# A change to a kernel

A Trainium2 kernel in Tile. Each change is traced through the code before it is run; then its result is given, and at the end why.

## The inputs

From the reference program:

~~~python
kernel_name = 'mk_seq_postln_d1_jaxref_r4_fa05a4'
~~~

The reference program's inputs, by name, type and shape:

~~~text
L0_attn_x: float32 [8, 1024, 256]
L0_attn_Wq: float32 [256, 256]
L0_attn_bq: float32 [256]
L0_attn_Wk: float32 [256, 256]
L0_attn_bk: float32 [256]
L0_attn_Wv: float32 [256, 256]
L0_attn_bv: float32 [256]
L0_attn_Wo: float32 [256, 256]
L0_attn_bo: float32 [256]
L0_ffn_router_w0: float32 [256, 32]
L0_ffn_wg0: float32 [32, 256, 128]
L0_ffn_wu0: float32 [32, 256, 128]
L0_ffn_wd0: float32 [32, 128, 256]
L0_ffn_router_w1: float32 [256, 32]
L0_ffn_wg1: float32 [32, 256, 128]
L0_ffn_wu1: float32 [32, 256, 128]
L0_ffn_wd1: float32 [32, 128, 256]
~~~

## The kernel

This version passes the check below. Parts that the changes do not touch are left out, as marked.

~~~python
from collections import defaultdict
from contextlib import ExitStack, nullcontext
import numpy as np
import concourse.bass as bass
import concourse.tile as tile
from concourse import mybir
from concourse.bass import ds, ts
from concourse.masks import make_identity
from concourse._compat import with_exitstack
F32 = mybir.dt.float32
BF16 = mybir.dt.bfloat16
I32 = mybir.dt.int32
U32 = mybir.dt.uint32
AF = mybir.ActivationFunctionType
ALU = mybir.AluOpType
AX = mybir.AxisListType
P = 128
B, L, D = 8, 1024, 256
H, DH = 16, 16
E, HID, TOPK = 32, 128, 2
NG = H // 4
NTB = L // P
NT = B * NTB
NU = B * NG
CAP = B * L
BLK = 128
NBLK = B * L * TOPK // BLK + E
NOWHERE = 1 << 22
EPS = 1e-5
SPU = 2 * NTB
SPB = NG * SPU
LEAD = 4
KQ = 96
QPARTS = (0, 1, 2, 0, 1, 0)
KPARTS = (0, 0, 0, 1, 1, 2)
def bc(ap, axis, n):
    ap = ap.unsqueeze(axis)
    shape = list(ap.shape)
    shape[axis] = n
    return ap.to_broadcast(shape)
@with_exitstack
def postln_attn_moe_kernel(ctx: ExitStack, tc: tile.TileContext, x, Wq, bq, Wk, bk, Wv, bv, Wo, bo,
                           rw0, wg0, wu0, wd0, rw1, wg1, wu1, wd1, rope, out):
    nc = tc.nc
    PSUM = bass.MemoryType.PSUM
    const = ctx.enter_context(tc.tile_pool(name="const", bufs=1))
    dram = ctx.enter_context(tc.tile_pool(name="dram", bufs=1, space=bass.MemoryType.DRAM))
    xs = [dram.tile([E * CAP, D], F32, name=f"xs{g}") for g in range(2)]
    md = [dram.tile([E * CAP, 2], F32, name=f"md{g}") for g in range(2)]
    yk = [dram.tile([2 * B * L + NBLK * BLK, D], F32, name=f"yk{g}") for g in range(2)]
    yd = dram.tile([B * L, D], F32, name="yd")
    qd = [dram.tile([H, 6, DH // 2, 2 * L], BF16, name=f"qd{i}") for i in range(2)]
    kd = [dram.tile([H, 6, DH // 2, 2 * L], BF16, name=f"kd{i}") for i in range(2)]
    avd = [dram.tile([H, 32, L], F32, name=f"avd{i}") for i in range(2)]
    rzd = [dram.tile([P, 64], F32, name=f"rzd{i}") for i in range(2)]
    xv = x.rearrange("b l d -> (b l) d").rearrange("(t p) d -> p t d", p=P)
    ydv = yd.rearrange("(t p) d -> p t d", p=P)
    order = tc.keep_in_program_order
    def load(dst, src):
        return order(nc.sync.dma_start(dst, src))
    ident = const.tile([P, P], F32, name="ident")
    make_identity(nc, ident)
    epsc = const.tile([P, 1], F32, name="epsc")
    nc.vector.memset(epsc, EPS)
    iota_e = const.tile([P, E], F32, name="iota_e")
    nc.gpsimd.iota(iota_e, pattern=[[1, E]], base=0, channel_multiplier=0,
                   allow_small_or_imprecise_dtypes=True)
    iota_p = const.tile([P, 1], F32, name="iota_p")
    nc.gpsimd.iota(iota_p, pattern=[[1, 1]], base=0, channel_multiplier=1,
                   allow_small_or_imprecise_dtypes=True)
    count = const.tile([P, 2 * E], F32, name="count")
    nc.vector.memset(count, 0.0)
    attn, after = ExitStack(), ExitStack()
    wpool = attn.enter_context(tc.tile_pool(name="wpool", bufs=1))
    cs = wpool.tile([P, 2, L], F32, name="cs")
    wqT = wpool.tile([P, 2, 2, P], F32, name="wqT")
    wkT = wpool.tile([P, 2, 2, P], F32, name="wkT")
    wvT = wpool.tile([P, 2, D], F32, name="wvT")
    bqc = wpool.tile([P, 2], F32, name="bqc")
    bkc = wpool.tile([P, 2], F32, name="bkc")
    identb = wpool.tile([P, P], BF16, name="identb")
    nc.vector.tensor_copy(identb, ident)
    vt = [wpool.tile([P, NTB, H, DH + 1], F32, name=f"vt{i}") for i in range(2)]
    qs = [wpool.tile([KQ + 3, 4, L], BF16, name=f"qs{i}") for i in range(3)]
    ks = [wpool.tile([KQ + 3, 4, L], BF16, name=f"ks{i}") for i in range(3)]
    def right(name, bufs):
        return after.enter_context(tc.tile_pool(name=name, bufs=bufs, side="right"))
    t1, t2, w4 = right("t1", 1), right("t2", 2), right("w4", 3)
    woT = t1.tile([P, 2, D], F32, name="woT")
    wr = t1.tile([P, 2, 2 * E], F32, name="wr")
    bob = t1.tile([P, D], F32, name="bob")
    zero = t1.tile([P, D], F32, name="zero")
    nowhere = t1.tile([P, E, 2], F32, name="nowhere")
    onesb = t1.tile([P, P], BF16, name="onesb")
    nc.vector.memset(onesb, 1.0)
    before = t1.tile([P, P], BF16, name="before")
    nc.gpsimd.memset(before, 1.0)
    nc.gpsimd.affine_select(out=before, in_=before, compare_op=ALU.is_gt, fill=0.0, base=0,
                            pattern=[[1, P]], channel_multiplier=-1)
    iota_t = t1.tile([P, NT], F32, name="iota_t")
    nc.gpsimd.iota(iota_t, pattern=[[2 * P, NT]], base=0, channel_multiplier=2,
                   allow_small_or_imprecise_dtypes=True)
    iota_k = t1.tile([P, 2], F32, name="iota_k")
    nc.gpsimd.iota(iota_k, pattern=[[1, 2]], base=0, channel_multiplier=0,
                   allow_small_or_imprecise_dtypes=True)
    p2 = after.enter_context(tc.tile_pool(name="p2", bufs=2, space=PSUM))
    p1 = attn.enter_context(tc.tile_pool(name="p1", bufs=3, space=PSUM))
    pa = attn.enter_context(tc.tile_pool(name="pa", bufs=1, space=PSUM))
    w8 = attn.enter_context(tc.tile_pool(name="w8", bufs=4))
    def ps2(name):
        return p2.tile([P, 2, 512], F32, tag="p2", name=name)
    def wide(name):
        return w8.tile([P, 2, L], F32, tag="w8", name=name)
    xin = {}
    def load_x(b):
        xin[b] = w8.tile([P, NTB, D], F32, tag="w8", name=f"xin{b}")
        load(xin[b], xv[:, ts(b, NTB), :])
    av = pa.tile([P, 512], F32, name="av")
    nc.vector.memset(av, 0.0)
    with tc.tile_pool(name="wload", bufs=1) as wl:
        wn = {}
        for name in "kqvo":
            wn[name] = wl.tile([P, 2, D], F32, name=f"w{name}")
# ... lines 124 to 126 left out
        load_x(0)
        for v, dst in ((bk, bkc), (bq, bqc)):
            for a in range(2):
                nc.scalar.dma_start(dst[:, a : a + 1], v.rearrange("(h a i) -> a h i", a=2, i=DH // 2)[a])
        load(cs, rope)
        for name in "vo":
            load(wn[name], w[name].rearrange("(c p) i -> p c i", p=P))
        bvc = wl.tile([P, 2], F32, name="bvc")
        load(bvc, bv.rearrange("(c p) -> p c", p=P))
        bo1 = wl.tile([P, D], F32, name="bo1")
        load(bo1, bo.partition_broadcast(P))
        for g, r in enumerate((rw0, rw1)):
            load(wr[:, :, ts(g, E)], r.rearrange("(c p) e -> p c e", p=P))
        for name, dst in (("k", wkT), ("q", wqT), ("v", wvT), ("o", woT)):
            ps = ps2(f"wT{name}")
            for ic in range(2):
                for oc in range(2):
                    nc.tensor.transpose(ps[:, ic, ts(oc, P)], wn[name][:, oc, ts(ic, P)], ident)
            for ic in range(2):
                if name in "qk":
                    for a in range(2):
                        nc.vector.tensor_copy(
                            dst[:, ic, a, :].rearrange("p (h i) -> p h i", h=H),
                            ps[:, ic, 0:D].rearrange("p (h a i) -> p h a i", a=2, i=DH // 2)[:, :, a, :])
                else:
                    nc.vector.tensor_copy(dst[:, ic, :], ps[:, ic, 0:D])
        bvr = wl.tile([P, 2, P], F32, name="bvr")
        nc.vector.memset(bvr, 1.0)
        for c in range(2):
            nc.vector.tensor_scalar_mul(bvr[:, c, :], bvr[:, c, :], bvc[:, c : c + 1])
        ps = ps2("psbo")
        for c in range(2):
            nc.tensor.matmul(ps[:, 0, 0:D], bvr[:, c, :], woT[:, c, :], start=(c == 0), stop=(c == 1))
        nc.vector.tensor_tensor(bob, bo1, ps[:, 0, 0:D], ALU.add)
    for i in range(3):
        nc.gpsimd.memset(ks[i][KQ : KQ + 3, :, :], 1.0)
    for v in vt:
        nc.gpsimd.memset(v[:, :, :, DH:], 1.0)
    nc.gpsimd.memset(zero, 0.0)
    nc.gpsimd.memset(nowhere[:, :, 0], float(NOWHERE))
    nc.gpsimd.memset(nowhere[:, :, 1], 0.0)
    a1 = attn.enter_context(tc.tile_pool(name="a1", bufs=1))
    a2 = attn.enter_context(tc.tile_pool(name="a2", bufs=2))
    a3 = attn.enter_context(tc.tile_pool(name="a3", bufs=3))
    ptp = attn.enter_context(tc.tile_pool(name="ptp", bufs=4))
    def zeros(g, q):
        def first(a):
            return a.rearrange("(e n) d -> n e d", e=E)[0:P]
        load(first(xs[g])[:, ts(q, 8), :], bc(zero, 1, 8))
        if q == 0:
            load(first(md[g]), nowhere)
    xT, raw, tmp = {}, {}, {}
    def make_xT(b, half):
        if half == 0:
            xT[b] = wide(f"xT{b}")
        ps = ps2(f"psx{b}_{half}")
        for t in range(4):
            for ic in range(2):
                nc.tensor.transpose(ps[:, ic, ts(t, P)], xin[b][:, half * 4 + t, ts(ic, P)], ident)
        nc.scalar.copy(xT[b][:, :, ts(half, 512)], ps)
    def project_qk(b, op, half):
        if half == 0:
            raw[b, op] = wide(f"raw{b}_{op}")
        ps = ps2(f"psqk{b}_{op}_{half}")
        w, bias = ((wqT, bqc), (wkT, bkc))[op]
        for a in range(2):
            for ic in range(2):
                nc.tensor.matmul(ps[:, a, :], w[:, ic, a, :], xT[b][:, ic, ts(half, 512)],
                                 start=(ic == 0), stop=(ic == 1))
        for a in range(2):
            nc.scalar.activation(raw[b, op][:, a, ts(half, 512)], ps[:, a, :], AF.Identity,
                                 bias=bias[:, a : a + 1])
    def rotate(b, op, eng):
        r = raw.pop((b, op))
        t = wide(f"rt{b}_{op}")
        cos, sin = cs[:, 0, :], cs[:, 1, :]
        for a in range(2):
            eng.tensor_tensor(t[:, a, :], r[:, a, :], sin, ALU.mult)
        for a in range(2):
            eng.tensor_tensor(r[:, a, :], r[:, a, :], cos, ALU.mult)
        eng.tensor_tensor(r[:, 0, :], r[:, 0, :], t[:, 1, :], ALU.subtract)
        eng.tensor_tensor(r[:, 1, :], r[:, 1, :], t[:, 0, :], ALU.add)
        h, m, l = raw[b, op] = [ptp.tile([P, 2, L], BF16, tag="pt", name=f"pt{b}_{op}_{i}") for i in range(3)]
        eng.tensor_copy(h, r)
        eng.tensor_tensor(r, r, h, ALU.subtract)
        eng.tensor_copy(m, r)
        eng.tensor_tensor(l, r, m, ALU.subtract)
    def store_parts(b, op, heads):
        pt = raw[b, op]
        dst, parts = ((qd, QPARTS), (kd, KPARTS))[op]
        rows = ds(heads.start * 8, len(heads) * 8)
        for i in sorted(range(6), key=lambda i: parts[i]):
            load(dst[b % 2][heads.start : heads.stop, i], pt[parts[i]][rows].rearrange("p a t -> p (a t)"))
    def load_stack(u, op):
        b, g = divmod(u, NG)
        src, dst = ((qd, qs), (kd, ks))[op]
        load(dst[u % 3][0:KQ], src[b % 2][ts(g, 4)].rearrange("h b i (a t) -> (b i a) h t", a=2))
    def project_v(b, half):
        ps = ps2(f"psv{b}_{half}")
        v4 = ps.rearrange("p a (c d) -> p (a c) d", d=D)
        for t in range(4):
            for ic in range(2):
                nc.tensor.matmul(v4[:, t, :], xT[b][:, ic, ts(half * 4 + t, P)], wvT[:, ic, :],
                                 start=(ic == 0), stop=(ic == 1))
        nc.scalar.copy(vt[b % 2][:, ts(half, 4), :, 0:DH], v4.rearrange("p t (h i) -> p t h i", h=H))
    negm, negp = {}, {}
    def max_tile(m):
        v, k = divmod(m, 2 * NTB)
        u, half = divmod(v, 2)
        t, j = divmod(k, 4)
        if k == 0:
            negm[v] = a2.tile([P, NTB // 2, 4], F32, tag="negm", name=f"negm{v}")
        ps = ps2(f"psm{v}_{k}")
        for c in range(2):
            nc.tensor.matmul(ps[:, c, :], qs[u % 3][0:KQ, j, ds(half * 512 + t * P, P)],
                             ks[u % 3][0:KQ, j, ts(c, 512)], start=True, stop=True)
        nc.vector.tensor_reduce(negm[v][:, t, j : j + 1], ps.rearrange("p a n -> p (a n)"), AX.X,
                                ALU.max, negate=True)
    def max_split(v):
        n = negm.pop(v)
        negp[v] = pt = a2.tile([P, NTB // 2, 3, 4], BF16, tag="negp", name=f"negp{v}")
        nc.vector.tensor_copy(pt[:, :, 0, :], n)
        nc.vector.tensor_tensor(n, n, pt[:, :, 0, :], ALU.subtract)
        nc.vector.tensor_copy(pt[:, :, 1, :], n)
        nc.vector.tensor_tensor(pt[:, :, 2, :], n, pt[:, :, 1, :], ALU.subtract)
    def max_turn(v):
        u, half = divmod(v, 2)
        pt = negp.pop(v)
        ps = p2.tile([P, L], BF16, tag="p2", name=f"psn{v}")
        for t in range(NTB // 2):
            nc.tensor.transpose(ps[0:12, ts(t, P)], pt[:, t].rearrange("p s j -> p (s j)"), identb)
        nm = a2.tile([12, 512], BF16, tag="nm", name=f"nm{v}")
        nc.scalar.copy(nm, ps[0:12, 0:512])
        load(qs[u % 3][KQ : KQ + 3, :, ts(half, 512)], nm)
    es = {}
    def score(u, s, j):
        half, c = divmod(s, NTB)
        if j == 0:
            es[u, s] = a3.tile([P, 4, 512], F32, tag="es", name=f"es{u}_{s}")
        ps = p1.tile([P, 512], F32, tag="p1", name=f"pss{u}_{s}_{j}")
        nc.tensor.matmul(ps, ks[u % 3][:, j, ts(c, P)], qs[u % 3][:, j, ts(half, 512)],
                         start=True, stop=True)
        nc.scalar.activation(es[u, s][:, j, :], ps, AF.Exp, scale=DH ** -0.5)
    def values(u, s):
        half, c = divmod(s, NTB)
        b, g = divmod(u, NG)
        e = es.pop((u, s))
        for j in range(4):
            nc.tensor.matmul(av[ds(32 * j, DH + 1), :], vt[b % 2][:, c, 4 * g + j, :], e[:, j, :],
                             start=(c == 0), stop=(c == NTB - 1))
        if c == NTB - 1:
            ev = a2.tile([P, 512], F32, tag="ev", name=f"ev{u}_{half}")
            nc.scalar.copy(ev, av)
            load(avd[b % 2][ts(g, 4), :, ts(half, 512)], ev)
    def layernorm_stats(pool, rows, n, name):
        st = pool.tile([P, n, 6], F32, tag="bst", name=f"bst{name}")
        mv = pool.tile([P, n, 2], F32, tag="mv", name=f"mv{name}")
        for i in range(n):
            nc.vector.bn_stats(st[:, i, :], rows[:, i, :])
            nc.vector.bn_aggr(mv[:, i, :], st[:, i, :])
        nc.scalar.activation(mv[:, :, 1], mv[:, :, 1], AF.Sqrt, bias=epsc)
        nc.vector.reciprocal(mv[:, :, 1], mv[:, :, 1])
        return mv
    NH = NTB // 2
    S = 2 * NH
    class Tail:
        def __init__(self, b, half):
            self.b, self.half = b, half
            self.nm = f"{b}_{half}"
            self.tiles = ds(b * NTB + half * NH, NH)
            self.slots = ts(half, S)
        def load_rows(self):
            self.rows = t2.tile([P, NH, D], F32, tag="rows", name=f"rows{self.nm}")
            load(self.rows, xv[:, self.tiles, :])
        def add_bo(self):
            nc.gpsimd.tensor_tensor(self.rows, self.rows, bc(bob, 1, NH), ALU.add)
        def sums(self):
            src = avd[self.b % 2][:, :, ts(self.half, 512)]
            self.z = t1.tile([P, 64], F32, tag="z", name=f"z{self.nm}")
            load(self.z, src[:, DH, :].rearrange("h (t n) -> h t n", n=64))
            self.at = w4.tile([P, 2, 512], F32, tag="w4", name=f"at{self.nm}")
            for c in range(2):
                load(self.at[:, c, :], src[ts(c, 8), 0:DH, :])
        def inverse(self):
            rz = rzd[self.half]
            nc.vector.reciprocal(self.z, self.z)
            load(rz, self.z)
            self.rz = w4.tile([P, 2, 512], F32, tag="w4", name=f"rz{self.nm}")
            for c in range(2):
                load(self.rz[:, c, :], bc(rz.rearrange("(h t) n -> h (t n)", h=H)[ts(c, 8)], 1, DH))
        def scale(self):
            nc.vector.tensor_tensor(self.at, self.at, self.rz, ALU.mult)
        def out_proj(self, t):
            ps = ps2(f"pso{self.nm}_{t}")
            for i in range(2):
                for c in range(2):
                    nc.tensor.matmul(ps[:, i, 0:D], self.at[:, c, ts(t + i, P)], woT[:, c, :],
                                     start=(c == 0), stop=(c == 1))
            r = self.rows[:, t : t + 2, :]
            nc.vector.tensor_tensor(r, ps[:, :, 0:D], r, ALU.add)
        def stats(self):
            self.mv = layernorm_stats(t2, self.rows, NH, f"a{self.nm}")
        def norm(self):
            for i in range(NH):
                nc.vector.tensor_scalar(self.rows[:, i, :], self.rows[:, i, :], self.mv[:, i, 0:1],
                                        self.mv[:, i, 1:2], op0=ALU.subtract, op1=ALU.mult)
        def keep(self):
            load(ydv[:, self.tiles, :], self.rows)
        def logits(self):
            ps = ps2(f"pst{self.nm}")
            for t in range(NH):
                for ic in range(2):
                    nc.tensor.transpose(ps[:, ic, ts(t, P)], self.rows[:, t, ts(ic, P)], ident)
            self.yT = yT = w4.tile([P, 2, 512], F32, tag="w4", name=f"yT{self.nm}")
            nc.scalar.copy(yT, ps)
        def logits_b(self):
            self.lg = t1.tile([P, NH, 2 * E], F32, tag="lg", name=f"lg{self.nm}")
            pl = ps2(f"psl{self.nm}")
            for t in range(NH):
                for ic in range(2):
                    nc.tensor.matmul(pl[:, 0, ts(t, 2 * E)], self.yT[:, ic, ts(t, P)], wr[:, ic, :],
                                     start=(ic == 0), stop=(ic == 1))
            nc.scalar.copy(self.lg.rearrange("p t e -> p (t e)"), pl[:, 0, 0 : NH * 2 * E])
        def softmax(self):
            lg = self.lg.rearrange("p t (g e) -> p (t g) e", g=2)
            m = t1.tile([P, S], F32, tag="rm", name=f"rm{self.nm}")
            nc.vector.tensor_reduce(m, lg, AX.X, ALU.max)
            nc.vector.tensor_tensor(lg, lg, bc(m, 2, E), ALU.subtract)
            nc.scalar.activation(lg, lg, AF.Exp)
            nc.vector.tensor_reduce(m, lg, AX.X, ALU.add)
            nc.vector.reciprocal(m, m)
            nc.vector.tensor_tensor(lg, lg, bc(m, 2, E), ALU.mult)
        def top(self):
            self.m8 = t1.tile([P, S, 8], F32, tag="m8", name=f"m8{self.nm}")
            self.i8 = t1.tile([P, S, 8], U32, tag="i8", name=f"i8{self.nm}")
            lg = self.lg.rearrange("p t (g e) -> p (t g) e", g=2)
            for s in range(S):
                nc.vector.max(self.m8[:, s, :], lg[:, s, :])
                nc.vector.max_index(self.i8[:, s, :], self.m8[:, s, :], lg[:, s, :])
        def chosen(self):
            i8 = self.i8[:, :, 0:2].rearrange("p (t g) k -> p t g k", g=2)
            m8 = self.m8[:, :, 0:2].rearrange("p (t g) k -> p t g k", g=2)
            self.ix = ix = t1.tile([P, NH, 2, 2], F32, tag="ix", name=f"ix{self.nm}")
            nc.vector.tensor_copy(ix, i8)
            self.mt = mt = t2.tile([P, NH, 2, 2, 2], F32, tag="mt", name=f"mt{self.nm}")
# ... lines 372 to 375 left out
            self.oh = oh = t1.tile([P, NH, 2, 2, E], F32, tag="oh", name=f"oh{self.nm}")
# ... lines 377 to 379 left out
        def ranks_a(self):
            oh = self.oh.rearrange("p t g k e -> p (t g) k e")
            self.c = c = t1.tile([P, NH, 2 * E], BF16, tag="rc", name=f"rc{self.nm}")
            self.cum = cum = t1.tile([P, NH + 1, 2 * E], BF16, tag="rcum", name=f"rcum{self.nm}")
            nc.vector.tensor_tensor(c.rearrange("p t (g e) -> p (t g) e", g=2), oh[:, :, 0, :], oh[:, :, 1, :],
                                    ALU.add)
            nc.vector.memset(cum[:, 0, :], 0.0)
            for t in range(NH):
                nc.vector.tensor_tensor(cum[:, t + 1, :], cum[:, t, :], c[:, t, :], ALU.add)
        def ranks_b(self):
# ... lines 390 to 397 left out
            r = t1.tile([P, NH, 2 * E], F32, tag="rr", name=f"rr{self.nm}")
# ... lines 399 to 403 left out
            rk = t1.tile([P, NH * 4], F32, tag="rk", name=f"rk{self.nm}")
            nc.vector.tensor_reduce(rk, oh.rearrange("p t g k e -> p (t g k) e"), AX.X, ALU.add)
            self.spos = t2.tile([P, NH * 4], I32, tag="spos", name=f"spos{self.nm}")
            nc.vector.scalar_tensor_tensor(self.spos, self.ix.rearrange("p t g k -> p (t g k)"), float(CAP),
                                           rk, op0=ALU.mult, op1=ALU.add)
        def scatter(self, t, g, dst, src, name):
            for k in range(2):
                s = (t * 2 + g) * 2 + k
                sca = order(nc.gpsimd.indirect_dma_start(
                    out=dst[g][:, :],
                    out_offset=bass.IndirectOffsetOnAxis(ap=self.spos[:, s : s + 1], axis=0),
                    in_=src(k), in_offset=None))
                tc.declare_no_dep(sca.ins, group=f"{name}{g}", reason="each row has a slot of its own")
                tc.add_to_no_dep_group(f"{name}{g}", sca.ins)
        def scatter_rows(self, t, g):
            self.scatter(t, g, xs, lambda k: self.rows[:, t, :], "rows")
        def scatter_meta(self, t, g):
            self.scatter(t, g, md, lambda k: self.mt[:, t, g, k, :], "meta")
        def tasks(self):
# ... lines 423 to 426 left out
            yield 4, self.scale
            yield 5, lambda: self.out_proj(0)
            yield 7, lambda: self.out_proj(2)
            yield 9, self.stats
            yield 10, self.norm
# ... lines 432 to 439 left out
            for g in range(2):
                wait = 8 * g + (1000 * g if self.b == B - 1 else 0)
                for t in range(NH):
                    yield 22 + 2 * t + wait, lambda t=t, g=g: self.scatter_rows(t, g)
                for t in range(NH):
                    yield 39 + 2 * t + wait, lambda t=t, g=g: self.scatter_meta(t, g)
    todo = defaultdict(list)
    def at(step, task):
        todo[step].append(task)
    for b in range(1, B):
        s0 = SPB * (b - 1) - 8
        at(s0 - 4, lambda b=b: load_x(b))
        for half in range(2):
            at(s0 + half, lambda b=b, h=half: make_xT(b, h))
            for op in range(2):
                at(s0 + 2 + 4 * op + 2 * half, lambda b=b, o=op, h=half: project_qk(b, o, h))
            at(SPB * (b - 1) + 2 + 2 * half, lambda b=b, h=half: project_v(b, h))
        for op in range(2):
            at(s0 + 6 + 6 * op, lambda b=b, o=op: rotate(b, o, nc.gpsimd))
            at(s0 + 20 + 14 * op, lambda b=b, o=op: store_parts(b, o, range(H)))
    for u in range(2, NU):
        for op in range(2):
            at(SPU * (u - 2), lambda u=u, o=op: load_stack(u, o))
    for v in range(2 * NU):
        at(NTB * v - LEAD, lambda v=v: max_split(v))
        at(NTB * v - LEAD + 1, lambda v=v: max_turn(v))
    for b in range(B):
        for half in range(2):
            for s, task in Tail(b, half).tasks():
                at(SPB * (b + 1) - NTB * (1 - half) + 1 + s, task)
    def run(step):
        for task in todo.pop(step, []):
            task()
    for half in range(2):
        make_xT(0, half)
    for op in (1, 0):
        for half in range(2):
            project_qk(0, op, half)
    for op in (1, 0):
        rotate(0, op, nc.vector)
        store_parts(0, op, range(4))
        load_stack(0, op)
        store_parts(0, op, range(4, H))
    for op in (1, 0):
        load_stack(1, op)
    for half in range(2):
        project_v(0, half)
    for i in range(8):
        g, q = divmod(i, 4)
        at(8 * i, lambda g=g, q=q: zeros(g, q))
    NS = SPU * NU
    for step in range(-NTB - LEAD, NS + 1):
        m = 2 * (step + NTB + LEAD)
        more = m < 4 * NTB * NU
        u, s = divmod(step, SPU)
        live = 0 <= step < NS
        if live:
            score(u, s, 0)
# ... lines 498 to 503 left out
        if more:
            max_tile(m + 1)
        if step >= 1:
            values(*divmod(step - 1, SPU))
        run(step)
    attn.close()
    weights = ((wg0, wu0, wd0), (wg1, wu1, wd1))
    def load_experts(pool, g):
        wgu = pool.tile([P, E, 2, 2, HID], F32, name=f"wgu{g}")
        wdn = pool.tile([P, E, D], F32, name=f"wdn{g}")
        def part(q, i):
            es = ts(q, 2)
            if i == 2:
                load(wdn[:, es, :], weights[g][2][es].rearrange("e p f -> p e f"))
            else:
                load(wgu[:, es, i].rearrange("p e j f -> p e (j f)"),
                     weights[g][i][es].rearrange("e (p j) f -> p e (j f)", j=2))
        return (wgu, wdn), [lambda q=q, i=i: part(q, i) for q in range(E // 2) for i in range(3)]
    kp = ctx.enter_context(tc.tile_pool(name="kp", bufs=1))
    far = kp.tile([P, 1], F32, name="far")
    nc.vector.memset(far, float(NOWHERE))
    m2 = ctx.enter_context(tc.tile_pool(name="m2", bufs=2))
    m3 = ctx.enter_context(tc.tile_pool(name="m3", bufs=3))
    m4 = ctx.enter_context(tc.tile_pool(name="m4", bufs=4))
    m8 = ctx.enter_context(tc.tile_pool(name="m8", bufs=9))
    ex0, dpx = ExitStack(), ExitStack()
    wts = [None, None]
    wts[0], parts = load_experts(ex0.enter_context(tc.tile_pool(name="we0", bufs=1)), 0)
    dp = dpx.enter_context(tc.tile_pool(name="dp", bufs=1))
    d2 = dpx.enter_context(tc.tile_pool(name="d2", bufs=2))
    for i, part in enumerate(parts):
        at(NS + 5 + i // 4, part)
    for step in sorted(todo):
        run(step)
    def small(shape, name, dt=F32):
        return dp.tile(shape, dt, name=name)
    def keep(shape, name, dt=F32):
        return kp.tile(shape, dt, name=name)
# ... lines 542 to 547 left out
    ends, step = nb, 1
# ... lines 549 to 552 left out
        ends, step = nxt, 2 * step
# ... lines 554 to 557 left out
    NC = -(-NBLK // P)
    blk = small([P, 3, 2, NC], "blk")
    for g in range(2):
        for c in range(NC):
            o = d2.tile([P, E], F32, tag="bo", name=f"bo{g}_{c}")
            o2 = d2.tile([P, E], F32, tag="bo2", name=f"bo2{g}_{c}")
            v = d2.tile([P, 4], F32, tag="bv", name=f"bv{g}_{c}")
# ... lines 565 to 576 left out
            nc.vector.tensor_tensor(v[:, 3:4], v[:, 0:1], v[:, 2:3], ALU.min)
            nc.vector.tensor_tensor(ov, v[:, 0:1], v[:, 3:4], ALU.subtract)
            nc.vector.scalar_tensor_tensor(r0, e, float(CAP), v[:, 3:4], op0=ALU.mult, op1=ALU.add)
    sel = small([P, 2, P], "sel")
# ... lines 581 to 586 left out
    for i in range(3):
        diag = d2.tile([P, 2 * NC, P], F32, tag="diag", name=f"diag{i}")
        for c in range(2 * NC):
            nc.vector.tensor_scalar_mul(diag[:, c, :], ident,
                                        blk[:, i].rearrange("p g c -> p (g c)")[:, c : c + 1])
        dst, lhs = (tab, sel[:, i, :]) if i < 2 else (pso, ones)
        nc.tensor.matmul(dst[:, 0 : 2 * NC * P], lhs, diag.rearrange("p i n -> p (i n)"), start=(i != 1),
                         stop=(i != 0))
    def rows_of(ps):
        return ps[:, 0 : 2 * NC * P].rearrange("p (g n) -> p g n", g=2)[:, :, 0:NBLK]
    br = keep([2, 2, NBLK], "br", I32)
    nc.vector.tensor_copy(br, rows_of(tab)[0:2])
    sh = keep([P, 2, NBLK], "sh", BF16)
    nc.vector.tensor_copy(sh, rows_of(pso))
    dpx.close()
    after.close()
    px = ctx.enter_context(tc.tile_pool(name="px", bufs=2, space=PSUM))
    pg = ctx.enter_context(tc.tile_pool(name="pg", bufs=2, space=PSUM))
    ph = ctx.enter_context(tc.tile_pool(name="ph", bufs=2, space=PSUM))
    py = ctx.enter_context(tc.tile_pool(name="py", bufs=2, space=PSUM))
    st, expert, row0 = {}, {}, {}
    xload = []
    AHEAD = 4
    def registers(engine, what, g, n, top, into, after):
        with tc.issue_after(after) if after is not None else nullcontext():
            _, v = nc.values_load_multi_w_load_instructions(
                br[what : what + 1, g, n : n + AHEAD], engines=[engine], min_val=0, max_val=top,
                skip_runtime_bounds_check_because="the table holds no others")
        for i in range(AHEAD):
            into[g, n + i] = v[i]
    def fetch(g, n):
        if n % AHEAD == 0:
            registers(mybir.EngineType.SP, 1, g, n, E * CAP - BLK, row0, xload[-1] if xload else None)
        r0 = row0.pop((g, n))
        xb = m4.tile([P, D], F32, tag="xb", name=f"xb{g}_{n}")
        load(xb, xs[g][ds(r0, BLK), :])
        mb = m8.tile([P, 2], F32, tag="mb", name=f"mb{g}_{n}")
        xload.append(load(mb, md[g][ds(r0, BLK), :]).ins)
        st[g, n] = [xb, mb]
    def turn(g, n):
        xb = st[g, n][0]
        ps = px.tile([P, 2, BLK], F32, tag="px", name=f"px{g}_{n}")
        for j in range(2):
            order(nc.tensor.transpose(ps[:, j, :], xb[:, j:D:2], ident))
        xbT = m3.tile([P, 2, BLK], F32, tag="xbT", name=f"xbT{g}_{n}")
        order(nc.vector.tensor_copy(xbT, ps))
        st[g, n].append(xbT)
    def up(g, n):
        xbT = st[g, n][2]
        wgu, _ = wts[g]
# ... lines 637 to 639 left out
        pgu = pg.tile([P, 512], F32, tag="pg", name=f"pgu{g}_{n}")
# ... lines 641 to 646 left out
        h = m2.tile([P, HID], F32, tag="h", name=f"h{g}_{n}")
# ... lines 648 to 650 left out
        at = m2.tile([P, 1], F32, tag="at", name=f"at{g}_{n}")
        order(nc.vector.scalar_tensor_tensor(at, iota_p, sh[:, g, n : n + 1], far, op0=ALU.is_lt, op1=ALU.mult))
        order(nc.vector.tensor_tensor(at, at, mb[:, 0:1], ALU.add))
        to = m8.tile([P, 1], I32, tag="to", name=f"to{g}_{n}")
        order(nc.vector.scalar_tensor_tensor(to, iota_p, float(2 * B * L + n * BLK), at, op0=ALU.add, op1=ALU.min))
        st[g, n] += [h, to]
    def turn_h(g, n):
        h = st[g, n][3]
        ps = ph.tile([P, BLK], F32, tag="ph", name=f"ph{g}_{n}")
        order(nc.tensor.transpose(ps, h, ident))
        hT = m2.tile([P, BLK], F32, tag="hT", name=f"hT{g}_{n}")
        order(nc.scalar.copy(hT, ps))
        st[g, n].append(hT)
    def down(g, n):
        _, mb, _, _, to, hT = st.pop((g, n))
        e = expert.pop((g, n))
        wdn = wts[g][1]
        pyt = py.tile([P, D], F32, tag="py", name=f"py{g}_{n}")
        order(nc.tensor.matmul(pyt, hT, wdn[:, ds(e, 1), :].rearrange("p e f -> p (e f)"), start=True,
                                    stop=True))
        yb = m3.tile([P, D], F32, tag="yb", name=f"yb{g}_{n}")
# ... lines 672 to 677 left out
    def group(g, between):
        for n in range(NBLK + 7):
            for lag, stage in ((0, fetch), (5, up), (3, turn), (6, turn_h), (7, down)):
                if 0 <= n - lag < NBLK:
                    stage(g, n - lag)
            between(n)
    wts[1], parts = load_experts(ctx.enter_context(tc.tile_pool(name="we1", bufs=1, side="right")), 1)
    def between(n):
        if n % 3 == 2 and n < 3 * len(parts):
            parts[n // 3]()
    group(0, between)
    ex0.close()
    fp = ctx.enter_context(tc.tile_pool(name="fp", bufs=1))
    f3 = ctx.enter_context(tc.tile_pool(name="f3", bufs=6))
    f4 = ctx.enter_context(tc.tile_pool(name="f4", bufs=4))
    acc = fp.tile([P, NT, D], F32, name="acc")
    ov = out.rearrange("b l d -> (b l) d").rearrange("(t p) d -> p t d", p=P)
    part = {}
    def rows_in(g, ct, i):
        if g == 0:
            load(acc[:, ts(i, ct), :], ydv[:, ts(i, ct), :])
        r = part[g, i] = f3.tile([P, 2, 2, D], F32, tag="r", name=f"r{g}_{i}")
        load(r[:, 0:ct].rearrange("p t k d -> p t (k d)"),
             yk[g][0 : 2 * B * L].rearrange("(t p k) d -> p t (k d)", p=P, k=2)[:, ts(i, ct), :])
    def pair(g, ct, i):
        r = part[g, i]
        nc.gpsimd.tensor_tensor(r[:, 0:ct, 0, :], r[:, 0:ct, 0, :], r[:, 0:ct, 1, :], ALU.add)
    def add(g, ct, i):
        rows = acc[:, ts(i, ct), :]
        nc.vector.tensor_tensor(rows, rows, part.pop((g, i))[:, 0:ct, 0, :], ALU.add)
    def between(n):
        ct, every = 2, 4
        i, k = divmod(n - 1, every)
        for when, lag, task in ((0, 0, rows_in), (1, 1, pair), (2, 2, add)):
            if k == when and 0 <= i - lag < NT // ct:
                task(0, ct, i - lag)
    group(1, between)
    CT = 2
    NF = NT // CT
# ... lines 717 to 719 left out
    for i in range(NF):
# ... lines 721 to 724 left out
        rows = acc[:, ts(i, CT), :]
        mv = layernorm_stats(f4, rows, CT, f"f{i}")
        nb = f4.tile([P, CT], F32, tag="nb", name=f"nbf{i}")
# ... lines 728 to 736 left out
def rope_table():
    inv = np.float32(1.0) / np.float32(10000.0) ** (np.arange(0, DH, 2, dtype=np.float32) / np.float32(DH))
    freqs = np.outer(inv, np.arange(L, dtype=np.float32))
    rows = np.stack([np.cos(freqs), np.sin(freqs)], axis=1).astype(np.float32)
    return np.ascontiguousarray(np.tile(rows, (H, 1, 1)))
_INS = ["L0_attn_x", "L0_attn_Wq", "L0_attn_bq", "L0_attn_Wk", "L0_attn_bk", "L0_attn_Wv", "L0_attn_bv",
        "L0_attn_Wo", "L0_attn_bo", "L0_ffn_router_w0", "L0_ffn_wg0", "L0_ffn_wu0", "L0_ffn_wd0",
        "L0_ffn_router_w1", "L0_ffn_wg1", "L0_ffn_wu1", "L0_ffn_wd1"]
def kernel(**inputs):
# ... lines 746 to 750 left out
    args = [nc.dram_tensor(name, a.shape, mybir.dt.from_np(a.dtype), kind="ExternalInput").ap()
            for name, a in arrays.items()]
    args.append(nc.dram_tensor("out_0_dram", (B, L, D), F32, kind="ExternalOutput").ap())
# ... lines 754 to 758 left out
~~~

## The check

Each version is built for the chip and then run in the instruction-level simulator with its race detector on. The run must end, and the outputs must be finite and agree with the reference within bounds. A version can fail by a data race, a semaphore race, a deadlock, NaN or inf, wrong values, a read of memory that it has not written, or a refusal by the build. The simulator fills memory that was never written with NaN and refuses most reads of bytes that still belong to an earlier tile. Tile gives a tile its slot at its first write; tiles of one tag take their slots in the order in which the code first writes them, while other ready work may be reordered; a deadlock over slots is found when the kernel is built. The race detector takes semaphore waits and drains, with what follows from them, as order. Queue order serves between TensorE's matmuls and transposes, except in the row-tile case below; on another engine it does not order a compute instruction's write after an earlier compute instruction's read, whatever the distance. It also counts as data races, when nothing orders them, two engines on one PSUM bank and 32-partition quadrant, reads included; two matmuls from different row tiles of one tiling mode into one bank and quadrant; and two Pool instructions in which different Q7 cores both read or both write the same 16 partitions, the cores being counted from each operand's start partition. A wait on an engine's compute instruction covers its earlier compute instructions. Most reads of SBUF or PSUM bytes last written under another tensor's name are refused, padding included.

## Change 1, to the kernel above

~~~diff
--- before.py
+++ after.py
@@ -8,6 +8,7 @@
 from concourse.masks import make_identity
 from concourse._compat import with_exitstack
 F32 = mybir.dt.float32
+F32R = mybir.dt.float32r
 BF16 = mybir.dt.bfloat16
 I32 = mybir.dt.int32
 U32 = mybir.dt.uint32
@@ -49,8 +50,8 @@
     md = [dram.tile([E * CAP, 2], F32, name=f"md{g}") for g in range(2)]
     yk = [dram.tile([2 * B * L + NBLK * BLK, D], F32, name=f"yk{g}") for g in range(2)]
     yd = dram.tile([B * L, D], F32, name="yd")
-    qd = [dram.tile([H, 6, DH // 2, 2 * L], BF16, name=f"qd{i}") for i in range(2)]
-    kd = [dram.tile([H, 6, DH // 2, 2 * L], BF16, name=f"kd{i}") for i in range(2)]
+    qd = [dram.tile([H, 2, 6, DH // 2, L], BF16, name=f"qd{i}") for i in range(2)]
+    kd = [dram.tile([H, 2, 6, DH // 2, L], BF16, name=f"kd{i}") for i in range(2)]
     avd = [dram.tile([H, 32, L], F32, name=f"avd{i}") for i in range(2)]
     rzd = [dram.tile([P, 64], F32, name=f"rzd{i}") for i in range(2)]
     xv = x.rearrange("b l d -> (b l) d").rearrange("(t p) d -> p t d", p=P)
@@ -70,27 +71,37 @@
                    allow_small_or_imprecise_dtypes=True)
     count = const.tile([P, 2 * E], F32, name="count")
     nc.vector.memset(count, 0.0)
-    attn, after = ExitStack(), ExitStack()
-    wpool = attn.enter_context(tc.tile_pool(name="wpool", bufs=1))
+    make, attn, after, rest = (ExitStack() for _ in range(4))
+    def pool(stack, name, bufs, side="left", **kw):
+        return stack.enter_context(tc.tile_pool(name=name, bufs=bufs, side=side, **kw))
+    t2 = pool(rest, "t2", 2, "right")
+    t1, w4 = pool(after, "t1", 1, "right"), pool(after, "w4", 4, "right")
+    a1, a2, a3 = (pool(attn, f"a{i}", i, "right") for i in (1, 2, 3))
+    qs, ks, vt, free = [None] * 3, [None] * 3, [None] * 2, {}
+    def ring(stack, i):
+        r = pool(stack, f"ring{i}", 1, "right")
+        qs[i], ks[i] = (r.tile([KQ + 3, 4, L], BF16, name=f"{n}{i}") for n in ("qs", "ks"))
+    def values_of(stack, i):
+        vt[i] = pool(stack, f"vt{i}", 1, "right").tile([P, NTB, H, DH + 1], F32, name=f"vt{i}")
+    ring(attn, (NU - 1) % 3)
+    values_of(attn, (B - 1) % 2)
+    for step, what, i in ((SPU * (NU - 1), ring, (NU - 2) % 3), (SPU * (NU - 2), ring, (NU - 3) % 3),
+                          (SPB * (B - 1), values_of, B % 2)):
+        free[step] = ExitStack()
+        what(free[step], i)
+    wpool = pool(make, "wpool", 1)
     cs = wpool.tile([P, 2, L], F32, name="cs")
-    wqT = wpool.tile([P, 2, 2, P], F32, name="wqT")
-    wkT = wpool.tile([P, 2, 2, P], F32, name="wkT")
-    wvT = wpool.tile([P, 2, D], F32, name="wvT")
+    wqT, wkT = ([wpool.tile([P, 2, 2, P], F32R, name=f"w{n}T{i}") for i in range(2)] for n in "qk")
+    wvT = [wpool.tile([P, 2, D], F32R, name=f"wvT{i}") for i in range(2)]
     bqc = wpool.tile([P, 2], F32, name="bqc")
     bkc = wpool.tile([P, 2], F32, name="bkc")
-    identb = wpool.tile([P, P], BF16, name="identb")
+    zero = wpool.tile([P, D], F32, name="zero")
+    nowhere = wpool.tile([P, E, 2], F32, name="nowhere")
+    identb = a1.tile([P, P], BF16, name="identb")
     nc.vector.tensor_copy(identb, ident)
-    vt = [wpool.tile([P, NTB, H, DH + 1], F32, name=f"vt{i}") for i in range(2)]
-    qs = [wpool.tile([KQ + 3, 4, L], BF16, name=f"qs{i}") for i in range(3)]
-    ks = [wpool.tile([KQ + 3, 4, L], BF16, name=f"ks{i}") for i in range(3)]
-    def right(name, bufs):
-        return after.enter_context(tc.tile_pool(name=name, bufs=bufs, side="right"))
-    t1, t2, w4 = right("t1", 1), right("t2", 2), right("w4", 3)
-    woT = t1.tile([P, 2, D], F32, name="woT")
+    woT = [t1.tile([P, 2, D], F32R, name=f"woT{i}") for i in range(2)]
     wr = t1.tile([P, 2, 2 * E], F32, name="wr")
     bob = t1.tile([P, D], F32, name="bob")
-    zero = t1.tile([P, D], F32, name="zero")
-    nowhere = t1.tile([P, E, 2], F32, name="nowhere")
     onesb = t1.tile([P, P], BF16, name="onesb")
     nc.vector.memset(onesb, 1.0)
     before = t1.tile([P, P], BF16, name="before")
@@ -103,18 +114,21 @@
     iota_k = t1.tile([P, 2], F32, name="iota_k")
     nc.gpsimd.iota(iota_k, pattern=[[1, 2]], base=0, channel_multiplier=0,
                    allow_small_or_imprecise_dtypes=True)
-    p2 = after.enter_context(tc.tile_pool(name="p2", bufs=2, space=PSUM))
-    p1 = attn.enter_context(tc.tile_pool(name="p1", bufs=3, space=PSUM))
-    pa = attn.enter_context(tc.tile_pool(name="pa", bufs=1, space=PSUM))
-    w8 = attn.enter_context(tc.tile_pool(name="w8", bufs=4))
+    p2 = pool(after, "p2", 2, space=PSUM)
+    p1 = pool(attn, "p1", 3, space=PSUM)
+    pa = pool(attn, "pa", 1, space=PSUM)
+    w4k = pool(make, "w4k", 2)
+    xp = pool(make, "xp", 1)
+    rp = pool(make, "rp", 3)
     def ps2(name):
         return p2.tile([P, 2, 512], F32, tag="p2", name=name)
-    def wide(name):
-        return w8.tile([P, 2, L], F32, tag="w8", name=name)
     xin = {}
-    def load_x(b):
-        xin[b] = w8.tile([P, NTB, D], F32, tag="w8", name=f"xin{b}")
-        load(xin[b], xv[:, ts(b, NTB), :])
+    def load_x(b, half):
+        xin[b, half] = w4k.tile([P, 4, D], F32, tag="xin", name=f"xin{b}_{half}")
+        load(xin[b, half], xv[:, ds(b * NTB + half * 4, 4), :])
+    def split(hi, lo, src):
+        nc.scalar.copy(hi, src)
+        nc.vector.tensor_tensor(lo, src, hi, ALU.subtract)
     av = pa.tile([P, 512], F32, name="av")
     nc.vector.memset(av, 0.0)
     with tc.tile_pool(name="wload", bufs=1) as wl:
@@ -124,7 +138,8 @@
         w = {"q": Wq, "k": Wk, "v": Wv, "o": Wo}
         for name in "kq":
             nc.scalar.dma_start(wn[name], w[name].rearrange("(c p) i -> p c i", p=P))
-        load_x(0)
+        for half in range(2):
+            load_x(0, half)
         for v, dst in ((bk, bkc), (bq, bqc)):
             for a in range(2):
                 nc.scalar.dma_start(dst[:, a : a + 1], v.rearrange("(h a i) -> a h i", a=2, i=DH // 2)[a])
@@ -133,6 +148,7 @@
             load(wn[name], w[name].rearrange("(c p) i -> p c i", p=P))
         bvc = wl.tile([P, 2], F32, name="bvc")
         load(bvc, bv.rearrange("(c p) -> p c", p=P))
+        wof = wl.tile([P, 2, D], F32, name="wof")
         bo1 = wl.tile([P, D], F32, name="bo1")
         load(bo1, bo.partition_broadcast(P))
         for g, r in enumerate((rw0, rw1)):
@@ -145,18 +161,19 @@
             for ic in range(2):
                 if name in "qk":
                     for a in range(2):
-                        nc.vector.tensor_copy(
-                            dst[:, ic, a, :].rearrange("p (h i) -> p h i", h=H),
-                            ps[:, ic, 0:D].rearrange("p (h a i) -> p h a i", a=2, i=DH // 2)[:, :, a, :])
+                        split(*(w[:, ic, a, :].rearrange("p (h i) -> p h i", h=H) for w in dst),
+                              ps[:, ic, 0:D].rearrange("p (h a i) -> p h a i", a=2, i=DH // 2)[:, :, a, :])
                 else:
-                    nc.vector.tensor_copy(dst[:, ic, :], ps[:, ic, 0:D])
+                    split(dst[0][:, ic, :], dst[1][:, ic, :], ps[:, ic, 0:D])
+                    if name == "o":
+                        nc.scalar.copy(wof[:, ic, :], ps[:, ic, 0:D])
         bvr = wl.tile([P, 2, P], F32, name="bvr")
         nc.vector.memset(bvr, 1.0)
         for c in range(2):
             nc.vector.tensor_scalar_mul(bvr[:, c, :], bvr[:, c, :], bvc[:, c : c + 1])
         ps = ps2("psbo")
         for c in range(2):
-            nc.tensor.matmul(ps[:, 0, 0:D], bvr[:, c, :], woT[:, c, :], start=(c == 0), stop=(c == 1))
+            nc.tensor.matmul(ps[:, 0, 0:D], bvr[:, c, :], wof[:, c, :], start=(c == 0), stop=(c == 1))
         nc.vector.tensor_tensor(bob, bo1, ps[:, 0, 0:D], ALU.add)
     for i in range(3):
         nc.gpsimd.memset(ks[i][KQ : KQ + 3, :, :], 1.0)
@@ -165,69 +182,69 @@
     nc.gpsimd.memset(zero, 0.0)
     nc.gpsimd.memset(nowhere[:, :, 0], float(NOWHERE))
     nc.gpsimd.memset(nowhere[:, :, 1], 0.0)
-    a1 = attn.enter_context(tc.tile_pool(name="a1", bufs=1))
-    a2 = attn.enter_context(tc.tile_pool(name="a2", bufs=2))
-    a3 = attn.enter_context(tc.tile_pool(name="a3", bufs=3))
-    ptp = attn.enter_context(tc.tile_pool(name="ptp", bufs=4))
+    ptp = pool(make, "ptp", 6)
     def zeros(g, q):
         def first(a):
             return a.rearrange("(e n) d -> n e d", e=E)[0:P]
         load(first(xs[g])[:, ts(q, 8), :], bc(zero, 1, 8))
         if q == 0:
             load(first(md[g]), nowhere)
-    xT, raw, tmp = {}, {}, {}
+    xT, raw, pt = {}, {}, {}
     def make_xT(b, half):
-        if half == 0:
-            xT[b] = wide(f"xT{b}")
         ps = ps2(f"psx{b}_{half}")
+        x = xin.pop((b, half))
         for t in range(4):
             for ic in range(2):
-                nc.tensor.transpose(ps[:, ic, ts(t, P)], xin[b][:, half * 4 + t, ts(ic, P)], ident)
-        nc.scalar.copy(xT[b][:, :, ts(half, 512)], ps)
+                nc.tensor.transpose(ps[:, ic, ts(t, P)], x[:, t, ts(ic, P)], ident)
+        xT[b, half] = [xp.tile([P, 2, 512], F32R, tag=f"xT{i}", name=f"xT{b}_{half}_{i}") for i in range(2)]
+        split(*xT[b, half], ps)
+    def products(out, lhs, rhs):
+        steps = [(i, j, c) for i, j in ((0, 0), (0, 1), (1, 0)) for c in range(2)]
+        for i, j, c in steps:
+            nc.tensor.matmul(out, lhs(i, c), rhs(j, c), start=(i, j, c) == steps[0], stop=(i, j, c) == steps[-1])
     def project_qk(b, op, half):
-        if half == 0:
-            raw[b, op] = wide(f"raw{b}_{op}")
+        x = xT[b, half]
         ps = ps2(f"psqk{b}_{op}_{half}")
         w, bias = ((wqT, bqc), (wkT, bkc))[op]
+        raw[b, op, half] = r = rp.tile([P, 2, 512], F32, tag="raw", name=f"raw{b}_{op}_{half}")
         for a in range(2):
-            for ic in range(2):
-                nc.tensor.matmul(ps[:, a, :], w[:, ic, a, :], xT[b][:, ic, ts(half, 512)],
-                                 start=(ic == 0), stop=(ic == 1))
+            products(ps[:, a, :], lambda i, c: w[i][:, c, a, :], lambda j, c: x[j][:, c, :])
         for a in range(2):
-            nc.scalar.activation(raw[b, op][:, a, ts(half, 512)], ps[:, a, :], AF.Identity,
-                                 bias=bias[:, a : a + 1])
-    def rotate(b, op, eng):
-        r = raw.pop((b, op))
-        t = wide(f"rt{b}_{op}")
-        cos, sin = cs[:, 0, :], cs[:, 1, :]
+            nc.scalar.activation(r[:, a, :], ps[:, a, :], AF.Identity, bias=bias[:, a : a + 1])
+    def rotate(b, op, half, eng):
+        r = raw.pop((b, op, half))
+        t = w4k.tile([P, 2, 512], F32, tag="rt", name=f"rt{b}_{op}_{half}")
+        cos, sin = (cs[:, i, ts(half, 512)] for i in range(2))
         for a in range(2):
             eng.tensor_tensor(t[:, a, :], r[:, a, :], sin, ALU.mult)
         for a in range(2):
             eng.tensor_tensor(r[:, a, :], r[:, a, :], cos, ALU.mult)
         eng.tensor_tensor(r[:, 0, :], r[:, 0, :], t[:, 1, :], ALU.subtract)
         eng.tensor_tensor(r[:, 1, :], r[:, 1, :], t[:, 0, :], ALU.add)
-        h, m, l = raw[b, op] = [ptp.tile([P, 2, L], BF16, tag="pt", name=f"pt{b}_{op}_{i}") for i in range(3)]
-        eng.tensor_copy(h, r)
+        h, m, l = pt[b, op, half] = [ptp.tile([P, 2, 512], BF16, tag="pt", name=f"pt{b}_{op}_{half}_{i}")
+                                     for i in range(3)]
+        copy = nc.scalar.copy if eng is nc.vector else eng.tensor_copy
+        copy(h, r)
         eng.tensor_tensor(r, r, h, ALU.subtract)
-        eng.tensor_copy(m, r)
+        copy(m, r)
         eng.tensor_tensor(l, r, m, ALU.subtract)
-    def store_parts(b, op, heads):
-        pt = raw[b, op]
+    def store_parts(b, op, half, heads=range(H)):
+        src = pt[b, op, half]
         dst, parts = ((qd, QPARTS), (kd, KPARTS))[op]
         rows = ds(heads.start * 8, len(heads) * 8)
         for i in sorted(range(6), key=lambda i: parts[i]):
-            load(dst[b % 2][heads.start : heads.stop, i], pt[parts[i]][rows].rearrange("p a t -> p (a t)"))
-    def load_stack(u, op):
+            load(dst[b % 2][heads.start : heads.stop, half, i], src[parts[i]][rows].rearrange("p a t -> p (a t)"))
+    def load_stack(u, op, half):
         b, g = divmod(u, NG)
         src, dst = ((qd, qs), (kd, ks))[op]
-        load(dst[u % 3][0:KQ], src[b % 2][ts(g, 4)].rearrange("h b i (a t) -> (b i a) h t", a=2))
+        load(dst[u % 3][0:KQ, :, ts(half, 512)],
+             src[b % 2][ts(g, 4), half].rearrange("h b i (a t) -> (b i a) h t", a=2))
     def project_v(b, half):
         ps = ps2(f"psv{b}_{half}")
         v4 = ps.rearrange("p a (c d) -> p (a c) d", d=D)
+        x = xT.pop((b, half))
         for t in range(4):
-            for ic in range(2):
-                nc.tensor.matmul(v4[:, t, :], xT[b][:, ic, ts(half * 4 + t, P)], wvT[:, ic, :],
-                                 start=(ic == 0), stop=(ic == 1))
+            products(v4[:, t, :], lambda i, c: x[i][:, c, ts(t, P)], lambda j, c: wvT[j][:, c, :])
         nc.scalar.copy(vt[b % 2][:, ts(half, 4), :, 0:DH], v4.rearrange("p t (h i) -> p t h i", h=H))
     negm, negp = {}, {}
     def max_tile(m):
@@ -316,12 +333,12 @@
                 load(self.rz[:, c, :], bc(rz.rearrange("(h t) n -> h (t n)", h=H)[ts(c, 8)], 1, DH))
         def scale(self):
             nc.vector.tensor_tensor(self.at, self.at, self.rz, ALU.mult)
+            self.a = [w4.tile([P, 2, 512], F32R, tag="w4", name=f"a{i}{self.nm}") for i in range(2)]
+            split(*self.a, self.at)
         def out_proj(self, t):
             ps = ps2(f"pso{self.nm}_{t}")
-            for i in range(2):
-                for c in range(2):
-                    nc.tensor.matmul(ps[:, i, 0:D], self.at[:, c, ts(t + i, P)], woT[:, c, :],
-                                     start=(c == 0), stop=(c == 1))
+            for k in range(2):
+                products(ps[:, k, 0:D], lambda i, c: self.a[i][:, c, ts(t + k, P)], lambda j, c: woT[j][:, c, :])
             r = self.rows[:, t : t + 2, :]
             nc.vector.tensor_tensor(r, ps[:, :, 0:D], r, ALU.add)
         def stats(self):
@@ -447,19 +464,23 @@
     def at(step, task):
         todo[step].append(task)
     for b in range(1, B):
-        s0 = SPB * (b - 1) - 8
-        at(s0 - 4, lambda b=b: load_x(b))
+        s0 = SPB * (b - 1) if b > 1 else -NTB - LEAD
         for half in range(2):
-            at(s0 + half, lambda b=b, h=half: make_xT(b, h))
-            for op in range(2):
-                at(s0 + 2 + 4 * op + 2 * half, lambda b=b, o=op, h=half: project_qk(b, o, h))
-            at(SPB * (b - 1) + 2 + 2 * half, lambda b=b, h=half: project_v(b, h))
-        for op in range(2):
-            at(s0 + 6 + 6 * op, lambda b=b, o=op: rotate(b, o, nc.gpsimd))
-            at(s0 + 20 + 14 * op, lambda b=b, o=op: store_parts(b, o, range(H)))
+            at(s0 - 4 + half, lambda b=b, h=half: load_x(b, h))
+            s = s0 + 7 * half
+            at(s, lambda b=b, h=half: make_xT(b, h))
+            for op in (1, 0):
+                at(s + 3 - 2 * op, lambda b=b, o=op, h=half: project_qk(b, o, h))
+                at(s + 3 - 2 * op, lambda b=b, o=op, h=half: rotate(b, o, h, nc.gpsimd))
+                at(s0 + 12 + 8 * half + 4 * (1 - op), lambda b=b, o=op, h=half: store_parts(b, o, h))
+            at(s + 5, lambda b=b, h=half: project_v(b, h))
+    for step, stack in free.items():
+        at(step, stack.close)
+    at(SPB * (B - 2) + 40, make.close)
     for u in range(2, NU):
-        for op in range(2):
-            at(SPU * (u - 2), lambda u=u, o=op: load_stack(u, o))
+        for half in range(2):
+            for op in (1, 0):
+                at(SPU * (u - 2), lambda u=u, o=op, h=half: load_stack(u, o, h))
     for v in range(2 * NU):
         at(NTB * v - LEAD, lambda v=v: max_split(v))
         at(NTB * v - LEAD + 1, lambda v=v: max_turn(v))
@@ -472,22 +493,26 @@
             task()
     for half in range(2):
         make_xT(0, half)
-    for op in (1, 0):
-        for half in range(2):
+        for op in (1, 0):
             project_qk(0, op, half)
-    for op in (1, 0):
-        rotate(0, op, nc.vector)
-        store_parts(0, op, range(4))
-        load_stack(0, op)
-        store_parts(0, op, range(4, H))
-    for op in (1, 0):
-        load_stack(1, op)
+            rotate(0, op, half, nc.gpsimd if (op, half) == (0, 1) else nc.vector)
+        project_v(0, half)
     for half in range(2):
-        project_v(0, half)
+        for op in (1, 0):
+            store_parts(0, op, half, range(4))
+            load_stack(0, op, half)
+        for op in (1, 0):
+            store_parts(0, op, half, range(4, H))
+    for half in range(2):
+        for op in (1, 0):
+            load_stack(1, op, half)
     for i in range(8):
         g, q = divmod(i, 4)
         at(8 * i, lambda g=g, q=q: zeros(g, q))
     NS = SPU * NU
+    for step in sorted(todo):
+        if step < -NTB - LEAD:
+            run(step)
     for step in range(-NTB - LEAD, NS + 1):
         m = 2 * (step + NTB + LEAD)
         more = m < 4 * NTB * NU
@@ -600,6 +625,7 @@
     nc.vector.tensor_copy(sh, rows_of(pso))
     dpx.close()
     after.close()
+    rest.close()
     px = ctx.enter_context(tc.tile_pool(name="px", bufs=2, space=PSUM))
     pg = ctx.enter_context(tc.tile_pool(name="pg", bufs=2, space=PSUM))
     ph = ctx.enter_context(tc.tile_pool(name="ph", bufs=2, space=PSUM))
~~~

### Trace

1. The diff, hunk by hunk.
   - A float32r dtype is added.
   - `qd`/`kd` become `[H, 2, 6, DH // 2, L]`, with the half as dim 1.
   - Pools are regrouped into stacks `make`, `attn`, `after`, `rest`. The three rings and two `vt` become right-side pools, three of them closed early through `free`. `w4` goes from 3 to 4 slots.
   - q/k/v/o weights become hi/lo float32r pairs. `zero`, `nowhere` and `identb` move.
   - The `w8` pool is replaced by `w4k` (tags xin, rt), `xp` (xT0, xT1) and `rp` (raw). `split` is new.
   - `wof` keeps a float32 Wo for `bob`. `ptp` gets 6 half-size slots.
   - `make_xT`, `project_qk`, `rotate`, `store_parts`, `load_stack`, `project_v` work per half, with three-term `products`.
   - `Tail.scale` splits `at`; `out_proj` uses the pairs.
   - The schedule is rewritten, with `make.close` at a step; `rest.close()` is added.

2. Pool order. The right side opens t2; t1, w4; a1, a2, a3; ring 1 (31 % 3); vt1; then ring 0, ring 2, vt0. With SPU = 16, SPB = 64 and NU = 32, the closes fall at 496 (ring 0), 480 (ring 2) and 448 (vt0). In time that is vt0, ring 2, ring 0, the reverse of opening. `attn.close()` then takes vt1, ring 1, a3..a1, followed by `after` and `rest`. On the left, `make` holds wpool, w4k, xp, rp, ptp; the `wl` block ends before `ptp` opens. PSUM closes pa and p1 above p2. Stack order holds.

3. Is a freed tile used after its close? vt0 last serves batch 6: step 448 issues `values(*divmod(step - 1, SPU))` for 447, then `run(448)` closes it. Ring 2 last serves u = 29 (values at 480), ring 0 u = 30 (values at 496); both precede the run of that step. The last `load_stack`, u = 31 at 464, writes ring 1. `make.close` is at 64*6+40 = 424; batch 7 has s0 = 384, its last projection at 396 and last `store_parts` at 408. `zeros` ends at 56. `identb`, needed until late, is in `a1`. All uses precede their closes.

4. Is the new DRAM layout read as written? A store writes `dst[...][heads, half, i]`, `[h, 8, 1024]`, from 8 rows per head by (a t) = 2*512. The load takes `[4, 6, 8, 1024]` and splits it with a=2, t=512: row (b i a) steps 8192, 1024, 512, which merge to 96 rows of step 512. The destination is `[0:KQ, :, ts(half, 512)]`, `[96, 4, 512]`. Token order matches q's and k's old use. Unit 0 reads heads 0..3, stored just before; unit 1's loads follow the stores of heads 4..15. For b = 2, stores end at s0+24 = 88 and unit 8 loads at 96; for b = 1 they end at 12 and unit 4 loads at 32.

5. Do the six `pt` slots deadlock? Startup takes 3 for (op 1, half 0), 3 for (op 0, half 0), then half 1 needs slots released by stores that stand later in the code. Those stores are sync DMAs: both half-0 ops, with the unit 0 half-0 loads between them, come before any half-1 store. They need only half-0 tiles and earlier loads. Sync can therefore go ahead while rotation waits. In batch b, `rotate(b, 1, 1)` at s0+8 waits for the op-1 half-0 store at s0+12, and `rotate(b, 0, 1)` at s0+10 for the one at s0+16. Could an earlier sync transfer depend on those rotations? The first unit of b loads at s0+32, and the preceding max, value and tail transfers belong to earlier data. The printed lines show no cycle.

6. Other slots. xT: half 1 is made at s0+7, after `project_v` of half 0 at s0+5, so one slot per tag serves. xin has two slots; `load_x(1)` is issued by the added pre-loop run at -16 and -15, before its use at -12. raw has three, each finished by its rotation. rt has two, used within a rotation.

7. `w4`: could at, rz, a0, a1 and the previous tail's yT need five slots? `scale` multiplies `self.at` by `self.rz` before `self.a` is written. That is the last read of rz, so its slot is free for the split. Even with yT alive, the set is yT, at, a0, a1: four. Some lines of `tasks` are left out, but this bound needs none of them.

8. Operands. `split` writes hi on ScalarE from PSUM into SBUF, then lo on VectorE with one PSUM input and one SBUF input. The Trainium skill's PSUM page allows one PSUM tensor input on VectorE, and both engines read PSUM there. In `scale` the source is SBUF, starting at partition 0 like the others, so the cross-quadrant hazard does not arise. Rotation on GpSimd touches only SBUF. Scalar and vector reads of one PSUM bank in the weight loop are ordered by Tile's bank tracking within a tensor.

9. Matmuls. Both operands of every `products` call are float32r; outputs are 128 partitions by 512 or 256 float32, within one bank. Six terms: hi·hi, hi·lo, lo·hi, each over c = 0, 1, with `start` only on the first and `stop` on the last. In `project_v`, v4 groups t = 0, 1 share a bank, but each finishes before the next starts. The PSUM page says a `first_mm` clears the bank's bits, not data, so the finished sum survives. `out_proj` uses separate banks k = 0, 1. The dropped lo·lo term is second order, so values should stay close. `bob` uses the unsplit `wof`, written in the "o" trip before the matmul.

10. Who writes the moved tiles? `vt` and `ks` are filled lists by the time of the `memset` loops; `zero` and `nowhere` keep their memsets; `identb` its copy. In the vector path `copy` becomes ScalarE with bf16 output to SBUF, legal.

11. Space in bytes per partition, small tiles at 32.
    - const 960.
    - t2 8832, printed t1 12608, w4 16384.
    - a1 256, a2 6464, a3 24576.
    - rings 49152, vt 17408.
    - Right sum 135680.
    - wpool 21824, w4k 16384, xp 8192, rp 12288, and the larger of wl 12320 and ptp 12288.
    - Left with const 71968.
    - Total 207648, against about 208 KiB (roughly 212992) by the Trainium skill's SBUF page.

    That leaves 5344. Lines of `chosen` and `ranks_b` are left out; the printed lines show no overflow. The expert phase lacks rings and es, and is smaller.

12. Weighing. No printed line gives a fault. The riskiest new access is half-1 `pt` reuse ahead of its stores; it closes because the half-0 stores precede every half-1 store on sync and need nothing from half 1. The early ring closes close by `values` preceding `run`. The remaining doubt is the thin space margin and the builder's float32r rules. Forecast: a pass.

Verdict before the run: it passes the check (chance of passing: 80 in 100).

### Result

The version passed the check.

## Why change 1 passed

A near version deadlocked:

~~~text
DeadlockException: Deadlock detected!
Tile rcum0_1_3690 (needed by I-3692, InstMemset from kernel.py::403) is waiting for a slot of tag 'rcum' of pool 't1' (bufs=1); all of that tag's slots are held by rcum0_0_3362.
Tile mt1_0_5735 (needed by I-5736, InstTensorTensor from kernel.py::390) is waiting for a slot of tag 'mt' of pool 't2' (bufs=2); all of that tag's slots are held by mt0_0_3287, mt0_1_3645.
Tile pt0_1_1_0_406 (needed by I-409, InstTensorCopy from kernel.py::227) is waiting for a slot of tag 'pt' of pool 'ptp' (bufs=6); all of that tag's slots are held by pt0_0_0_0_337, pt0_0_0_1_338, pt0_0_0_2_339, pt0_1_0_0_307, pt0_1_0_1_308, pt0_1_0_2_309.
[cut]
~~~

From that version to this one:

~~~diff
--- before.py
+++ after.py
@@ -502,5 +502,4 @@
             store_parts(0, op, half, range(4))
             load_stack(0, op, half)
-    for half in range(2):
         for op in (1, 0):
             store_parts(0, op, half, range(4, H))
~~~

The riskiest place is startup. `ptp` gives tag `pt` six slots, while batch 0 needs twelve tiles: three per `rotate`, for two ops and two halves. The half-0 rotations take all six, so the half-1 rotations wait for the half-0 stores, and each tile needs both `store_parts(0, op, half, range(4))` and `store_parts(0, op, half, range(4, H))`.

`load` wraps every sync DMA in `order`, so sync transfers keep program order. In the passing version the second inner `for op in (1, 0):` stands inside the same `for half in range(2):`. All half-0 stores therefore come before any half-1 store, and they depend only on half-0 tiles. The slots come free and half 1 proceeds.

The near version had an extra `for half in range(2):` there. Half 1's `range(4)` stores then preceded half 0's `range(4, H)` stores. They needed half-1 tiles, whose slots were held until those later half-0 stores ran. The message shows it: `pt0_1_1_0_406` waits while `pt0_0_0_*` and `pt0_1_0_*` hold all six slots. The `rcum` and `mt` waits are likely knock-on stalls.

Tile frees a slot only after all of its tile's accessors, and `order` in the code fixes the sync order. The build found the cycle, so the near version was never simulated. No run on a chip is shown.

The trace in hindsight. Step 5 decided it: half-0 stores "come before any half-1 store".

Step 3 is false in "(values at 480)" as ring 2's last use: `values` reads `vt` and `es`; the last ring 2 read is `score` at 479, and ring 0's is at 495. Step 12 repeats the slip in "The early ring closes close by `values` preceding `run`".

Step 5 is false in "The first unit of b loads at s0+32": for b = 1, s0 is -12 and unit 4 loads at 32, which is s0+44.

Step 7 rests partly on left-out lines of `tasks`, since they fix the order of the `at` and `yT` writes. Step 11 is false in "is smaller": during `group(0, between)` the pools `we0` and `we1` are both open at 98304 bytes each, and with the printed tiles of const, kp, m2, m3, m4 and m8 (15840) they come to 212448, above 207648. The pass settles that space and the builder's float32r rules admit this version.

To carry over. When a tile pool shrinks below the tiles one phase makes, list every store that ends each tile's life, and check that in the ordered DMA sequence they all come before the first transfer that needs a tile waiting for those slots.
